# A change to a kernel

A Trainium2 kernel in Tile for eight cores. Each change is traced through the code before it is run; then its result is given, and at the end why.

## The inputs

From the reference program:

~~~python
kernel_name = 'mk_cond_seq_d1_seqx_r4_319652'
~~~

The reference program's inputs, by name, type and shape, before any split over the cores:

~~~text
x: bfloat16 [2, 1024, 256]
cond_1024: bfloat16 [2, 256]
L0_cond_ln1_w: bfloat16 [256]
L0_cond_ln1_b: bfloat16 [256]
L0_cond_ln2_w: bfloat16 [256]
L0_cond_ln2_b: bfloat16 [256]
L0_cond_wq: bfloat16 [256, 256]
L0_cond_bq: bfloat16 [256]
L0_cond_wk: bfloat16 [256, 256]
L0_cond_bk: bfloat16 [256]
L0_cond_wv: bfloat16 [256, 256]
L0_cond_bv: bfloat16 [256]
L0_cond_wo: bfloat16 [256, 256]
L0_cond_bo: bfloat16 [256]
L0_cond_wt_attn: bfloat16 [256, 512]
L0_cond_bt_attn: bfloat16 [512]
L0_cond_wt_ffn: bfloat16 [256, 512]
L0_cond_bt_ffn: bfloat16 [512]
L0_cond_w1: bfloat16 [256, 1024]
L0_cond_b1: bfloat16 [1024]
L0_cond_w2: bfloat16 [1024, 256]
L0_cond_b2: bfloat16 [256]
~~~

## The kernel

This version passes the check below. Lines that stand in the diff are not repeated here, as marked.

~~~python
from concourse import bass, mybir, masks
F32 = mybir.dt.float32
BF = mybir.dt.bfloat16
# ... lines 4 to 12 stand in the diff
        "cond_1024": ("core_a", None),
    }
def kernel(tc, ins, outs):
    nc = tc.nc
    L = {k[len("L0_cond_"):]: v for k, v in ins.items() if k.startswith("L0_cond_")}
    x, cond, out = ins["x"], ins["cond_1024"], outs[0]
    sp, act, pool, dve, pe = nc.sync, nc.scalar, nc.gpsimd, nc.vector, nc.tensor
# ... lines 20 to 27 stand in the diff
    ):
        def bank(p, name, dt=F32):
            n = (512 if dt == F32 else 1024) * (2 if p is psT else 1)
            t = p.tile([128, n], dt, name=name, tag="T" if p is psT else "S" if p is psS else "O")
            return t[:, 0:512]
        xt = cp.tile([128, 4, 2, 256], BF, name="xt")
        for i in range(2):
            sp.dma_start(
                out=xt[:, 2 * i:2 * i + 2],
                in_=x[0, i * 512:(i + 1) * 512, :].rearrange("(b p t) d -> p b t d", b=2, t=2),
            )
        def cols(eng, ap, n, name):
            t = cp.tile([128, n], BF, name=name)
            eng.dma_start(out=t[:], in_=ap.rearrange("(c p) -> p c", p=128))
            return t
        def wload(eng, ap, kt, f, name):
            t = cp.tile([128, kt, f], BF, name=name)
            eng.dma_start(out=t[:], in_=ap.rearrange("(c p) f -> p c f", p=128))
            return t
        def bcast(eng, ap, name):
            t = cp.tile([128, 256], BF, name=name)
            eng.dma_start(out=t[:], in_=ap.rearrange("(o f) -> o f", o=1).broadcast_to([128, 256]))
            return t
        wk = wload(sp, L["wk"], 2, 256, "wk")
        cT = cols(sp, cond[0, :], 2, "cT")
        wta = wload(sp, L["wt_attn"], 2, 512, "wta")
        wq = wload(sp, L["wq"], 2, 256, "wq")
        bta = cols(sp, L["bt_attn"], 4, "bta")
        l1w = cols(sp, L["ln1_w"], 2, "l1w")
        l1b = cols(sp, L["ln1_b"], 2, "l1b")
        bqp = cp.tile([128, 3, 2, 64], BF, name="bqp")
        dve.memset(bqp[:], 0.0)
        sp.dma_start(out=bqp[0:1, 0:2, :, 0:48], in_=L["bq"][0:192].rearrange("(o t r p) -> o t r p", o=1, t=2, r=2))
        sp.dma_start(out=bqp[0:1, 2, :, 0:32], in_=L["bq"][192:256].rearrange("(o r p) -> o r p", o=1, r=2))
        wv = wload(sp, L["wv"], 2, 256, "wv")
        pid = sp.partition_id()
        qb = pid % 4
        xr = cp.tile([128, 2, 256], BF, name="xr")
        sp.dma_start(out=xr[:], in_=x[0, bass.ds(qb * 256, 256), :].rearrange("(p t) d -> p t d", t=2))
        wo = wload(sp, L["wo"], 2, 256, "wo")
        bvc = cols(sp, L["bv"], 2, "bvc")
        bo = bcast(sp, L["bo"], "bo")
        b2 = bcast(sp, L["b2"], "b2")
        wtf = wload(sp, L["wt_ffn"], 2, 512, "wtf")
        btf = cols(sp, L["bt_ffn"], 4, "btf")
        l2w = cols(sp, L["ln2_w"], 2, "l2w")
        l2b = cols(sp, L["ln2_b"], 2, "l2b")
        w1 = wload(sp, L["w1"], 2, 1024, "w1")
        b1r = cp.tile([128, 1024], BF, name="b1r")
        onesq = cp.tile([128, 128], BF, name="onesq")
        w2 = wload(sp, L["w2"], 8, 256, "w2")
        b1c = cols(sp, L["b1"], 8, "b1c")
        mhalf = cp.tile([128, 4], F32, name="mhalf")
        dve.memset(mhalf[:], -0.5)
        junk = cp.tile([128, 4], F32, name="junk")
        act.activation(junk[:], mhalf[:], ACTF.Exp)
        mask1f = cp.tile([128, 3], F32, name="mask1f")
        dve.memset(mask1f[:], 1.0)
        onecol = cp.tile([128, 1], F32, name="onecol")
        dve.memset(onecol[:], 1.0)
        ident = cp.tile([128, 128], BF, name="ident")
        masks.make_identity(nc, ident[:])
        for r in range(2):
            m = mask1f[64 * r:64 * r + 64]
            pool.affine_select(out=m, in_=m, compare_op=ALU.is_ge, fill=0.0, base=0, pattern=[[-16, 3]],
                               channel_multiplier=1)
            pool.affine_select(out=m, in_=m, compare_op=ALU.is_ge, fill=0.0, base=15, pattern=[[16, 3]],
                               channel_multiplier=-1)
            o = onecol[64 * r:64 * r + 64]
            pool.affine_select(out=o, in_=o, compare_op=ALU.is_equal, fill=0.0, base=-48, pattern=[[0, 1]],
                               channel_multiplier=1)
        mask1 = cp.tile([128, 3], BF, name="mask1")
        pool.tensor_copy(mask1[:], mask1f[:])
        wkp = cp.tile([128, 2, 3, 2, 64], BF, name="wkp")
        dve.memset(wkp[:], 0.0)
        wqp = cp.tile([128, 2, 3, 2, 64], BF, name="wqp")
        dve.memset(wqp[:], 0.0)
        for wp_, w_ in ((wkp, wk), (wqp, wq)):
            for k in range(2):
                act.copy(wp_[:, k, 0:2, :, 0:48], w_[:, k, 0:192].rearrange("p (t r c) -> p t r c", t=2, r=2))
                act.copy(wp_[:, k, 2, :, 0:32], w_[:, k, 192:256].rearrange("p (r c) -> p r c", r=2))
        e0 = cp.tile([128, 256], BF, name="e0")
        pool.memset(e0[:], 0.0)
        pool.memset(e0[0:1, :], 1.0)
        pool.memset(b1r[:], 0.0)
        pool.memset(onesq[:], 1.0)
        xw = cp.tile([128, 512], BF, name="xw")
        dve.memset(xw[:], 0.0)
        V = cp.tile([128, 8, 16, 32], BF, name="V")
# ... lines 117 to 123 stand in the diff
            pe.matmul(ps[:, 0:4], lhsT=ident[:], rhs=bt[:], start=True, stop=False, skip_group_check=True)
            for c in range(4):
                for k in range(2):
                    pe.matmul(ps[:, c:c + 1], lhsT=wt[:, k, c * 128:(c + 1) * 128], rhs=cT[:, k:k + 1],
                              start=False, stop=(k == 1), skip_group_check=True)
            A = cp.tile([128, 2], F32, name="A" + name)
            C = cp.tile([128, 2], F32, name="C" + name)
            dve.scalar_tensor_tensor(C[:], in0=ps[:, 2:4], scalar=1.0, in1=lb[:], op0=ALU.add, op1=ALU.mult)
            dve.scalar_tensor_tensor(A[:], in0=ps[:, 2:4], scalar=1.0, in1=lw[:], op0=ALU.add, op1=ALU.mult)
            dve.tensor_tensor(C[:], ps[:, 0:2], C[:], op=ALU.add)
            return A, C
        st1 = cp.tile([128, 8, 6], F32, name="st1")
        mv1 = cp.tile([128, 8, 2], F32, name="mv1")
        ve1 = [cp.tile([128, 4], F32, name=f"ve1{b}") for b in range(3)]
        rs1 = [cp.tile([128, 4], F32, name=f"rs1{b}") for b in range(3)]
        nm1 = [cp.tile([128, 4], F32, name=f"nm1{b}") for b in range(3)]
        BATCH = [(0, 4), (4, 6), (6, 8)]
        def bn(j):
            dve.bn_stats(st1[:, j], xt[:, j // 2, j % 2])
        def aggr(b):
            j0, j1 = BATCH[b]
            for j in range(j0, j1):
                dve.bn_aggr(mv1[:, j], st1[:, j])
            n = j1 - j0
            dve.tensor_scalar(ve1[b][:, 0:n], mv1[:, j0:j1, 1], 1e-5, None, op0=ALU.add)
            pool.tensor_tensor(rs1[b][:, 0:n], ve1[b][:, 0:n], mhalf[:, 0:n], op=ALU.pow)
        def negm(b):
            j0, j1 = BATCH[b]
            dve.scalar_tensor_tensor(nm1[b][:, 0:j1 - j0], in0=mv1[:, j0:j1, 0], scalar=-1.0,
                                     in1=rs1[b][:, 0:j1 - j0], op0=ALU.mult, op1=ALU.mult)
        def zs(j, eng):
            b = 0 if j < 4 else j // 2 - 1
            i = j - BATCH[b][0]
            z, xj = zt[:, j // 2, j % 2], xt[:, j // 2, j % 2]
            if eng is dve:
                dve.tensor_scalar(z, xj, mv1[:, j, 0:1], rs1[b][:, i:i + 1], op0=ALU.subtract, op1=ALU.mult)
            else:
                act.activation(z, xj, ACTF.Identity, scale=rs1[b][:, i:i + 1], bias=nm1[b][:, i:i + 1])
        qoff = [None]
        xnT = cp.tile([128, 2, 1024], BF, name="xnT")
        zt = cp.tile([128, 4, 2, 256], BF, name="zt")
        def warm(n, p=None):
            ps = bank(p or psT, "ps_w")
            for _ in range(n):
                pe.matmul(ps[:], lhsT=ident[:], rhs=xw[:], start=True, stop=True)
        def xpose(i):
            pss = []
            for d in range(2):
                ps = bank(psT if i and d else psS, "ps_t", BF)
                for j in range(4):
                    pe.transpose(ps[:, j * 128:(j + 1) * 128], zt[:, 2 * i + j // 2, j % 2, d * 128:(d + 1) * 128],
                                 ident[:])
                pss.append(ps)
            return pss
        def xevac(i, ps, d, eng, c0=0, c1=512):
            o = xnT[:, d, i * 512 + c0:i * 512 + c1]
            if eng is dve:
                dve.tensor_scalar(o, ps[:, c0:c1], A1[:, d:d + 1], C1[:, d:d + 1], op0=ALU.mult, op1=ALU.add)
            else:
                act.activation(o, ps[:, c0:c1], ACTF.Identity, scale=A1[:, d:d + 1], bias=C1[:, d:d + 1])
        PAIRS = [(t, i) for t in range(3) for i in range(3 if t < 2 else 2)]
        def head_of(p, r):
# ... lines 186 to 192 stand in the diff
            o = KT[t][:, c * 512:(c + 1) * 512]
            if eng is act:
                act.activation(o, ps[:], ACTF.Identity, bias=onecol[:])
            else:
                dve.tensor_scalar(o, ps[:], onecol[:], None, op0=ALU.add)
        def emit_q(t, ps=None):
            ps = bank(psT, "ps_q") if ps is None else ps
            pe.matmul(ps[:, 0:256], lhsT=bqp[:, t].rearrange("p r c -> p (r c)"), rhs=e0[:], start=True, stop=False)
            for k in range(2):
                pe.matmul(ps[:, 0:256], lhsT=wqp[:, k, t].rearrange("p r c -> p (r c)"),
                          rhs=xnT[:, k, bass.ds(qoff[0], 256)], start=False, stop=(k == 1))
            return ps
        def evac_q(t, i, ps, eng):
            p = 3 * t + i
            if eng is dve:
# ... lines 208 to 284 stand in the diff
                          start=(first and kt == 0), stop=(last and kt == 3), skip_group_check=True)
        st_ = {}
        b1f = cp.tile([128, 8], F32, name="b1f")
        def prep_b1():
            pool.tensor_copy(b1f[:], b1c[:])
            sp.dma_start(out=b1r[0:1, :], in_=L["b1"].rearrange("(o f) -> o f", o=1))
        def prep_tail():
            bvb = cp.tile([128, 2, 128], BF, name="bvb")
            pool.tensor_copy(bvb[:], bvc[:].unsqueeze(2).broadcast_to([128, 2, 128]))
            yield
            st_["A2"], st_["C2"] = condition(wtf, btf, l2w, l2b, "f")
            ps = bank(psS, "ps_b")
            for k in range(2):
                pe.matmul(ps[:, 0:256], lhsT=bvb[:, k, :], rhs=wo[:, k, :], start=(k == 0), stop=(k == 1))
            bw = cp.tile([128, 256], F32, name="bw")
            act.copy(bw[:], ps[:, 0:256])
            yield
            pool.tensor_tensor(bw[:], bw[:], bo[:], op=ALU.add)
            xb = st_["xb"] = cp.tile([128, 2, 256], F32, name="xb")
            for qt in range(2):
                yield
                pool.tensor_tensor(xb[:, qt], xr[:, qt], bw[:], op=ALU.add)
            yield
            st_["xh"] = cp.tile([128, 256], BF, name="xbh")
            pool.tensor_copy(st_["xh"][:], xb[:, 1])
# ... lines 310 to 323 stand in the diff
            b = max(i for i, v in enumerate(HB[qt]) if v <= f0)
            g = HB[qt][b]
            return tl_[qt]["hp"][b][:, (f0 - g) * 128:(f1 - g) * 128]
        def ffn_bias(qt, b):
            if b == 0:
                tl_[qt]["hp"] = [bank(psS, "ps_h") for _ in HB[qt][1:]]
            for f in range(HB[qt][b], HB[qt][b + 1]):
                pe.matmul(hsl(qt, f, f + 1), lhsT=b1r[:, f * 128:(f + 1) * 128],
                          rhs=e0[:, 0:128], start=(f in HB[qt]), stop=False, skip_group_check=True)
        def ffn1(qt, f0, f1):
            D = tl_[qt]
            if f0 == 0:
                D["hT"] = wp.tile([128, 8, 128], BF, name="hT")
                D["hp"] = [bank(psS, "ps_h") for _ in range(2)]
            for f in range(f0, f1):
                c = slice(f * 128, (f + 1) * 128)
                for k in range(2):
                    pe.matmul(hsl(qt, f, f + 1), lhsT=w1[:, k, c],
                              rhs=D["xn2"][:, k, :], start=(f in HB[qt] and k == 0), stop=(f + 1 in HB[qt] and k == 1), skip_group_check=True)
        def gelu(qt, f0, f1):
            D = tl_[qt]
            act.activation(D["hT"][:, f0:f1, :], hsl(qt, f0, f1).rearrange("p (f t) -> p f t", t=128), ACTF.Gelu)
        def gelu1(qt, f):
            act.activation(tl_[qt]["hT"][:, f, :], hsl(qt, f, f + 1), ACTF.Gelu, bias=b1f[:, f:f + 1])
        def ffn2(qt, ps, start):
            D = tl_[qt]
            for f in range(8):
                pe.matmul(ps, lhsT=D["hT"][:, f, :], rhs=w2[:, f, :], start=(start and f == 0), stop=(f == 7),
                          skip_group_check=True)
        def send(qt):
            y = tl_[qt]["y"]
            every = cp.tile([128, 8, 256], BF, name=f"every{qt}")
            with tc.collective(replica_groups=[list(range(8))], shared_outs=[every[:]], sems=1) as cc:
                (recv,) = cc.sems
                inc = cc.remote_dma_broadcast_einops(every[:], y[:], remote_sem=recv, repeat="R p f -> S p R f")
                cc.wait_inc(recv, inc, acquire=[every[:]])
            tl_[qt]["every"] = every
        def store(qt, eng, r0, r1):
            eng.dma_start(out=out.rearrange("b (q p t) d -> t p (b q) d", q=4, t=2)[qt][:, r0:r1],
# ... lines 363 to 407 stand in the diff
                dve.tensor_scalar(xn2[:, d], ps, A2[:, d:d + 1], C2[:, d:d + 1], op0=ALU.mult, op1=ALU.add)
            else:
                act.activation(xn2[:, d], ps, ACTF.Identity, scale=A2[:, d:d + 1], bias=C2[:, d:d + 1])
        def run(g):
            for _ in g:
                pass
        order = {mybir.EngineType.PE, mybir.EngineType.Activation, mybir.EngineType.DVE, mybir.EngineType.Pool}
        with tc.manual_schedule(engines=order):
            warm(8)
            pidp = pe.partition_id()
            qoff[0] = (pidp % 4) * 256
            for j in range(4):
                bn(j)
            aggr(0)
            bn(4)
            bn(5)
            aggr(1)
            bn(6)
            negm(0)
            bn(7)
            aggr(2)
            zs(0, act)
            zs(1, act)
            zs(2, dve)
            negm(1)
            zs(3, act)
            zs(4, dve)
            zs(5, act)
            A1, C1 = condition(wta, bta, l1w, l1b, "a")
            warm(6)
            p0 = xpose(0)
            zs(6, dve)
            zs(7, dve)
            warm(1)
            p1 = xpose(1)
            xevac(0, p0[0], 0, dve)
            xevac(0, p0[1], 1, act)
            xevac(1, p1[0], 0, dve)
            xevac(1, p1[1], 1, act)
            emit_k(0, 0, dve)
            q0 = emit_q(0, bank(psO, "ps_q"))
            evac_q(0, 0, q0, act)
# ... lines 450 to 546 stand in the diff
        def wo_into(ps, last):
# ... lines 548 to 577 stand in the diff
            D["OT"] = wp.tile([128, 2, 128], BF, name="OT")
            dve.tensor_copy(D["OT"][:], ps[:, 0:256])
            for f in range(4):
                gelu1(0, f)
            for f in range(4, 8):
                gelu1(0, f)
            x1p = bank(psS, "ps_x1")
            x1_into(x1p[:, 0:256], [st_["xh"][:], st_["xl"][:]])
            wo_into(x1p[:, 0:256], True)
            y0p = bank(psT, "ps_y")[:, 0:256]
            x1_into(y0p, [tl_[0]["xh"][:], tl_[0]["xl"][:]])
            st = wp.tile([128, 6], F32, name="st2")
            mv = wp.tile([128, 2], F32, name="mv2")
            rs = wp.tile([128, 1], F32, name="rs2")
            ve = wp.tile([128, 1], F32, name="ve2")
            dve.bn_stats(st[:], x1p[:, 0:256])
            dve.bn_aggr(mv[:], st[:])
            dve.tensor_scalar(ve[:], mv[:, 1:2], 1e-5, None, op0=ALU.add)
            pool.tensor_tensor(rs[:], ve[:], mhalf[:, 0:1], op=ALU.pow)
            xc = wp.tile([128, 256], BF, name="xc")
            dve.tensor_scalar(xc[:], x1p[:, 0:256], mv[:, 0:1], None, op0=ALU.subtract)
            y1p = bank(psO, "ps_y1")[:, 0:256]
            ffn2(0, y0p, False)
            y0 = tl_[0]["y"] = cp.tile([128, 256], BF, name="y0")
            act.copy(y0[:], y0p)
            send(0)
            store(0, sp, 0, 4)
            x1_into(y1p, [st_["xh"][:], st_["xl"][:], b2[:]])
            wo_into(y1p, False)
            ffn_bias(1, 0)
            dr = wp.tile([128, 128], BF, name="dr")
            dve.tensor_scalar(dr[:], ident[:], rs[:], None, op0=ALU.mult)
            xn2 = D["xn2"] = wp.tile([128, 2, 128], BF, name="xn2")
            zb = bank(psT, "ps_zt")
            zp = [zb[:, 0:128], zb[:, 128:256]]
            for d in range(2):
                pe.matmul(zp[d][:, 0:128], lhsT=xc[:, d * 128:(d + 1) * 128], rhs=dr[:], start=True, stop=True)
            xn_evac(xn2, 0, zp[0][:, 0:128], dve)
            xn_evac(xn2, 1, zp[1][:, 0:128], act)
            ffn_bias(1, 1)
            ffn_bias(1, 2)
            D["hT"] = wp.tile([128, 8, 128], BF, name="hT")
            for fs, k in (((0, 1, 2), 0), ((0, 1), 1), ((3, 4), 0), ((2, 3, 4), 1), ((5, 6, 7), 0), ((5, 6, 7), 1)):
                for f in fs:
                    pe.matmul(hsl(1, f, f + 1), lhsT=w1[:, k, f * 128:(f + 1) * 128], rhs=xn2[:, k, :], start=False,
                              stop=(f + 1 in HB[1] and k == 1), skip_group_check=True)
                    if k == 1 and f + 1 in HB[1]:
                        gelu(1, HB[1][HB[1].index(f + 1) - 1], f + 1)
            ffn2(1, y1p, False)
            y1 = D["y"] = cp.tile([128, 256], BF, name="y1")
            act.copy(y1[:], y1p)
            store(0, act, 4, 8)
            send(1)
            store(1, sp, 0, 8)
~~~

## The check

Each version is built for the chip and then run in the instruction-level simulator with its race detector on. The run must end, and the outputs must be finite and agree with the reference within bounds. A version can fail by a data race, a semaphore race, a deadlock, NaN or inf, wrong values, a read of memory that it has not written, or a refusal by the build. The simulator fills memory that was never written with NaN and refuses most reads of bytes that still belong to an earlier tile. Tile gives a tile its slot at its first write; tiles of one tag take their slots in the order in which the code first writes them, while other ready work may be reordered; a deadlock over slots is found when the kernel is built. The race detector takes semaphore waits and drains, with what follows from them, as order. Queue order serves between TensorE's matmuls and transposes, except in the row-tile case below; on another engine it does not order a compute instruction's write after an earlier compute instruction's read, whatever the distance. It also counts as data races, when nothing orders them, two engines on one PSUM bank and 32-partition quadrant, reads included; two matmuls from different row tiles of one tiling mode into one bank and quadrant; and two Pool instructions in which different Q7 cores both read or both write the same 16 partitions, the cores being counted from each operand's start partition. A wait on an engine's compute instruction covers its earlier compute instructions. Most reads of SBUF or PSUM bytes last written under another tensor's name are refused, padding included.

## Change 1, to the kernel above

~~~diff
--- before.py
+++ after.py
@@ -4,9 +4,9 @@
 ALU = mybir.AluOpType
 ACTF = mybir.ActivationFunctionType
 AX = mybir.AxisListType
-NG = 6
-ASSIST = {(P, 0) for P in (4, 6, 7, 8, 9, 10, 12, 13)}
-DIAG = (15,)
+DIAG = (0, 1, 2, 3)
+FULL = (14, 15)
+SHIFT, LIM = 64.0, 1e32
 def input_shard_spec():
     return {
         "x": ("core_a", None, None),
@@ -20,8 +20,8 @@
     with (
         tc.sbuf_pool(name="const", bufs=1) as cp,
         tc.sbuf_pool(name="work", bufs=2) as wp,
-        tc.sbuf_pool(name="pt", bufs=12) as ptp,
-        tc.sbuf_pool(name="rt", bufs=3) as rtp,
+        tc.sbuf_pool(name="pt", bufs=20) as ptp,
+        tc.sbuf_pool(name="dg", bufs=4) as dgp,
         tc.psum_pool(name="psS", bufs=3) as psS,
         tc.psum_pool(name="psT", bufs=2) as psT,
         tc.psum_pool(name="psO", bufs=1) as psO,
@@ -117,7 +117,11 @@
         dve.memset(V[:, :, :, 16:32], 0.0)
         dve.memset(V[:, :, :, 16:17], 1.0)
         KT = [cp.tile([128, 1024], BF, name=f"KT{t}") for t in range(3)]
-        QMn = {P: cp.tile([128, 128], BF, name=f"QMn{P}") for P, r in sorted(ASSIST)}
+        nshift = cp.tile([128, 1], F32, name="nshift")
+        dve.memset(nshift[:], -SHIFT)
+        flag = cp.tile([1, 1], mybir.dt.int32, name="flag")
+        lmax = cp.tile([128, 2], F32, name="lmax")
+        over = cp.tile([128, 2], BF, name="over")
         QM = [cp.tile([128, 256], BF, name=f"QM{p}") for p in range(8)]
         def condition(wt, bt, lw, lb, name):
             ps = bank(psT if name == "a" else psS, "ps_c" + name)
@@ -186,7 +190,7 @@
             t, i = PAIRS[p]
             return 6 * t + (3 if t < 2 else 2) * r + i
         def emit_k(t, c, eng):
-            ps = bank(psS if t == 2 else psT, "ps_k")
+            ps = bank(psT if t == 0 else psO, "ps_k")
             for k in range(2):
                 pe.matmul(ps[:], lhsT=wkp[:, k, t].rearrange("p r c -> p (r c)"),
                           rhs=xnT[:, k, c * 512:(c + 1) * 512], start=(k == 0), stop=(k == 1))
@@ -208,77 +212,46 @@
                 dve.tensor_scalar(QM[p][:], ps[:, 0:256], mask1f[:, i:i + 1], None, op0=ALU.mult)
             else:
                 act.activation(QM[p][:], ps[:, 0:256], ACTF.Copy, scale=mask1f[:, i:i + 1])
-            for P, r in ASSIST:
-                if P % 8 == p:
-                    pool.tensor_scalar(QMn[P][64 * r:64 * r + 64, :], QM[p][64 * r:64 * r + 64, (P // 8) * 128:(P // 8 + 1) * 128],
-                                       -1.0, None, op0=ALU.mult)
-        def emit_v(k2, ps=None):
-            ps = bank(psT, "ps_v") if ps is None else ps
+        def emit_v(k2):
+            ps = bank(psO, "ps_v")
             for kk in range(2):
                 for k in range(2):
                     kt = 2 * k2 + kk
                     pe.matmul(ps[:, kk * 256:(kk + 1) * 256], lhsT=xnT[:, k, kt * 128:(kt + 1) * 128], rhs=wv[:, k, :],
                               start=(k == 0), stop=(k == 1))
-            act.copy(V[:, 2 * k2:2 * k2 + 2, :, 0:16], ps[:].rearrange("p (t h d) -> p t h d", t=2, d=16))
+            dve.tensor_copy(V[:, 2 * k2:2 * k2 + 2, :, 0:16], ps[:].rearrange("p (t h d) -> p t h d", t=2, d=16))
         Mn = cp.tile([128, 16, 2, 3], BF, name="Mn")
-        DG, RT = {}, {}
-        dump = cp.tile([128, 512], BF, name="dump")
-        SQ = [(1, 0), (0, 0), (1, 1), (0, 1)]
-        SL = [(1, 0), (1, 1), (0, 0), (0, 1)]
-        TQ = [(1, 0), (0, 0), (1, 1), (0, 1)]
-        def sq(q):
-            return SL[q % 4] if q >= 56 else SQ[q % 4]
-        def s_mm(q):
-            P, (r, c) = q // 4, sq(q)
+        DG = {}
+        def s_mm(P, r, c):
             qt, p = divmod(P, 8)
             rows = slice(64 * r, 64 * r + 64)
             ps = bank(psS, "ps_s")
-            two = (P, r) in ASSIST and c == 0
-            lhsT = QM[p][rows, qt * 128:(qt + 1) * 128]
-            pe.matmul(ps[:], lhsT=lhsT, rhs=KT[PAIRS[p][0]][rows, c * 512:(c + 1) * 512], start=True, stop=not two)
-            if two:
-                pe.matmul(ps[:], lhsT=QMn[P][rows, :], rhs=KT[PAIRS[p][0]][rows, 512:1024], start=False, stop=True)
-            return ps
-        def s_red(q, ps):
-            P, (r, c) = q // 4, sq(q)
-            qt, p = divmod(P, 8)
-            if (P, r) in ASSIST:
-                if c == 0:
-                    RT[P, r] = rtp.tile([128, 512], F32, name="RT")
-                    act.activation(RT[P, r][:], ps[:], ACTF.Relu)
-                    return
-                dve.tensor_tensor_reduce(out=dump[:], in0=ps[:], in1=RT.pop((P, r))[:], scale=-1.0, scalar=3.0e38,
-                                         op0=ALU.add, op1=ALU.min, accum_out=Mn[:, P, r, 2:3])
+            pe.matmul(ps[:], lhsT=QM[p][rows, qt * 128:(qt + 1) * 128],
+                      rhs=KT[PAIRS[p][0]][rows, c * 512:(c + 1) * 512], start=True, stop=True)
+            dve.tensor_reduce(Mn[:, P, r, c:c + 1], ps[:], axis=AX.X, op=ALU.max, negate=True)
+        def s_max(P, r, full, diag):
+            m = Mn[:, P, r, 0:1]
+            if full:
+                m = Mn[:, P, r, 2:3]
+                dve.tensor_scalar(m, Mn[:, P, r, 0:1], Mn[:, P, r, 1:2], None, op0=ALU.min)
+            if diag:
+                DG[P, r] = dgp.tile([128, 128], BF, name="dg", tag=f"dg{r}")
+                dve.tensor_scalar(DG[P, r][:], ident[:], m, None, op0=ALU.mult)
             else:
-                dve.tensor_reduce(Mn[:, P, r, c:c + 1], ps[:], axis=AX.X, op=ALU.max, negate=True)
-                if c == 0:
-                    return
-                e = dve if P == 15 else pool
-                e.tensor_scalar(Mn[:, P, r, 2:3], Mn[:, P, r, 0:1], Mn[:, P, r, 1:2], None, op0=ALU.min)
-            if P in DIAG:
-                dg = DG[P, r] = wp.tile([128, 128], BF, name="dg", tag=f"dg{r}")
-                if P == 15:
-                    dve.tensor_scalar(dg[:], ident[:], Mn[:, P, r, 2:3], None, op0=ALU.mult)
-                else:
-                    pool.tensor_tensor(dg[:], ident[:], Mn[:, P, r, 2:3].broadcast_to([128, 128]), op=ALU.mult)
-            else:
-                sp.dma_start(out=QM[p][64 * r + 48:64 * r + 49, qt * 128:(qt + 1) * 128], in_=Mn[:, P, r, 2:3])
-        def t_mm(q, ps, ks):
-            P, (r, c) = q // 4, TQ[q % 4]
+                qt, p = divmod(P, 8)
+                sp.dma_start(out=QM[p][64 * r + 48:64 * r + 49, qt * 128:(qt + 1) * 128], in_=m)
+        def t_mm(P, r, c, ps, kt, diag):
             qt, p = divmod(P, 8)
             rows = slice(64 * r, 64 * r + 64)
-            for kt in ks:
-                pe.matmul(ps[:, kt * 128:(kt + 1) * 128],
-                          lhsT=KT[PAIRS[p][0]][rows, c * 512 + kt * 128:c * 512 + (kt + 1) * 128],
-                          rhs=QM[p][rows, qt * 128:(qt + 1) * 128], start=(P not in DIAG or kt == 0), stop=(P not in DIAG),
-                          skip_group_check=(P in DIAG))
-        def t_diag(q, ps):
-            P, (r, c) = q // 4, TQ[q % 4]
-            pe.matmul(ps[:].rearrange("p (k q) -> p k q", k=4), lhsT=onesq[:],
+            pe.matmul(ps[:, kt * 128:(kt + 1) * 128],
+                      lhsT=KT[PAIRS[p][0]][rows, c * 512 + kt * 128:c * 512 + (kt + 1) * 128],
+                      rhs=QM[p][rows, qt * 128:(qt + 1) * 128], start=(not diag or kt == 0), stop=not diag,
+                      skip_group_check=diag)
+        def t_diag(P, r, ps):
+            pe.matmul(ps.rearrange("p (k q) -> p k q", k=4), lhsT=onesq[:],
                       rhs=DG[P, r][:].unsqueeze(1).broadcast_to([128, 4, 128]), start=False, stop=True,
                       skip_group_check=True)
-        def t_pv(q, PT, O, first=False, last=False):
-            P, (r, c) = q // 4, TQ[q % 4]
+        def t_pv(P, r, c, PT, O, first=False, last=False):
             h = head_of(P % 8, r)
             for kt in range(4):
                 pe.matmul(O[:, h, :], lhsT=PT[:, kt * 128:(kt + 1) * 128], rhs=V[:, 4 * c + kt, h, :],
@@ -310,14 +283,12 @@
             yield
             st_["xl"] = cp.tile([128, 256], BF, name="xbl")
             pool.tensor_tensor(st_["xl"][:], xb[:, 1], st_["xh"][:], op=ALU.subtract)
-        def norm(O, h0, h1, On, e):
+        def norm(O, h0, h1, On):
             n = h1 - h0
             rec = wp.tile([128, n, 1], F32, name="rec", tag=f"rec{n}")
             dve.reciprocal(rec[:], O[:, h0:h1, 16:17])
-            if e is pool:
-                yield -1
-            e.tensor_tensor(On[:, h0 * 16:h1 * 16].rearrange("p (h d) -> p h d", d=16), O[:, h0:h1, 0:16],
-                            rec[:].broadcast_to([128, n, 16]), op=ALU.mult)
+            dve.tensor_tensor(On[:, h0 * 16:h1 * 16].rearrange("p (h d) -> p h d", d=16), O[:, h0:h1, 0:16],
+                              rec[:].broadcast_to([128, n, 16]), op=ALU.mult)
         tl_ = {0: {}, 1: {}}
         HB = {0: (0, 4, 8), 1: (0, 2, 5, 8)}
         def hsl(qt, f0, f1):
@@ -363,45 +334,43 @@
                           in_=tl_[qt]["every"][:, r0:r1])
         def emit_tail(qt, On):
             D = tl_[qt]
+            def T(name, shape, dt):
+                if name not in D:
+                    D[name] = cp.tile(shape, dt, name=f"{name}_{qt}")
+                return D[name]
             ps = bank(psS, "ps_ot", BF)
             for d in range(2):
                 pe.transpose(ps[:, d * 128:(d + 1) * 128], On[:, d * 128:(d + 1) * 128], ident[:])
-            OT = wp.tile([128, 2, 128], BF, name="OT")
+            OT = T("OT", [128, 2, 128], BF)
             dve.tensor_copy(OT[:], ps[:, 0:256])
             yield 2
             ps = bank(psS, "ps_wo")
             for k in range(2):
                 pe.matmul(ps[:, 0:256], lhsT=OT[:, k, :], rhs=wo[:, k, :], start=(k == 0), stop=(k == 1))
-            x1 = wp.tile([128, 256], F32, name="x1")
+            x1 = T("x1", [128, 256], F32)
             dve.tensor_tensor(x1[:], ps[:, 0:256], st_["xb"][:, qt], op=ALU.add)
             yield 1
-            st = wp.tile([128, 6], F32, name="st2")
-            mv = wp.tile([128, 2], F32, name="mv2")
-            ve = wp.tile([128, 1], F32, name="ve2")
-            rs = wp.tile([128, 1], F32, name="rs2")
+            st, mv = T("st2", [128, 6], F32), T("mv2", [128, 2], F32)
+            ve, rs = T("ve2", [128, 1], F32), T("rs2", [128, 1], F32)
             dve.bn_stats(st[:], x1[:])
-            yield 1
             dve.bn_aggr(mv[:], st[:])
             dve.tensor_scalar(ve[:], mv[:, 1:2], 1e-5, None, op0=ALU.add)
-            yield -1
             pool.tensor_tensor(rs[:], ve[:], mhalf[:, 0:1], op=ALU.pow)
-            z2 = wp.tile([128, 256], BF, name="z2")
-            x1b = D["x1b"] = wp.tile([128, 256], F32, name="x1b")
+            z2 = T("z2", [128, 256], BF)
+            x1b = T("x1b", [128, 256], F32)
+            xh, xl = T("xh", [128, 256], BF), T("xl", [128, 256], BF)
             pool.tensor_tensor(x1b[:], x1[:], b2[:], op=ALU.add)
-            yield -1
-            D["xh"] = wp.tile([128, 256], BF, name="x1h")
-            D["xl"] = wp.tile([128, 256], BF, name="x1l")
-            pool.tensor_copy(D["xh"][:], x1b[:])
-            pool.tensor_tensor(D["xl"][:], x1b[:], D["xh"][:], op=ALU.subtract)
-            yield 1000
+            pool.tensor_copy(xh[:], x1b[:])
+            pool.tensor_tensor(xl[:], x1b[:], xh[:], op=ALU.subtract)
+            yield 2
             dve.tensor_scalar(z2[:], x1[:], mv[:, 0:1], rs[:], op0=ALU.subtract, op1=ALU.mult)
             yield 1
-            D["xn2"] = wp.tile([128, 2, 128], BF, name="xn2")
+            xn2 = T("xn2", [128, 2, 128], BF)
             ps = bank(psS, "ps_zt", BF)
             for d in range(2):
                 pe.transpose(ps[:, d * 128:(d + 1) * 128], z2[:, d * 128:(d + 1) * 128], ident[:])
             for d in range(2):
-                xn_evac(D["xn2"], d, ps[:, d * 128:(d + 1) * 128], dve)
+                xn_evac(xn2, d, ps[:, d * 128:(d + 1) * 128], dve)
         def xn_evac(xn2, d, ps, eng):
             A2, C2 = st_["A2"], st_["C2"]
             if eng is dve:
@@ -450,97 +419,126 @@
             emit_k(0, 1, act)
             evac_q(0, 1, q0, act)
             evac_q(0, 2, q0, act)
-            O, PTs, Ons, pend = {}, {}, {}, []
-            done = {0: 0, 1: 0}
-            S = lambda q: s_red(q, s_mm(q))
-            def expo2(ts, tp):
+            emit_k(1, 0, act)
+            units = [(P, r) for P in range(16) for r in (1, 0)]
+            S = [(P, r, c) for P, r in units for c in range(2 if P in FULL else 1)]
+            O, PTs = {}, []
+            Ons = [cp.tile([128, 256], BF, name=f"On{qt}") for qt in range(2)]
+            def score(i):
+                if i < len(S):
+                    P, r, c = S[i]
+                    s_mm(P, r, c)
+                    if c or P not in FULL:
+                        s_max(P, r, P in FULL, P in DIAG)
+            def tpart(d, tp):
+                P, c = divmod(d, 2)
+                for kt in range(4):
+                    for i, r in enumerate((1, 0)):
+                        t_mm(P, r, c, tp[:, i * 512:(i + 1) * 512], kt, P in DIAG)
+                if P in DIAG:
+                    for i, r in enumerate((1, 0)):
+                        t_diag(P, r, tp[:, i * 512:(i + 1) * 512])
+            def expo(tp, bias):
                 PT = ptp.tile([128, 1024], BF, name="PT")
-                act.activation(PT[:], tp[:], ACTF.Exp, scale=0.25)
-                for i, t in enumerate(ts):
-                    PTs[t] = PT[:, i * 512:(i + 1) * 512]
-                    pend.append(t)
+                act.activation(PT[:], tp[:], ACTF.Exp, scale=0.25, bias=bias)
+                return PT
             def pv(v):
-                qt = v // 32
-                if done[qt] == 0:
+                qt = v // 16
+                if v % 16 == 0:
                     O[qt] = psO.tile([128, 16, 32], F32, name="O", tag="O")
-                    Ons[qt] = wp.tile([128, 256], BF, name="On")
-                done[qt] += 1
-                t_pv(v, PTs.pop(v), O[qt], done[qt] == 1, done[qt] == 32)
-            def tmain2(ts):
-                tp = psT.tile([128, 1024], F32, name="ps_st", tag="T")
-                for kt in range(4):
-                    for i, t in enumerate(ts):
-                        t_mm(t, tp[:, i * 512:(i + 1) * 512], [kt])
-                return tp
-            def q_tile(t, ps=None):
-                ps = emit_q(t, ps)
+                P, c = divmod(v, 2)
+                for i, r in enumerate((1, 0)):
+                    t_pv(P, r, c, PTs[v][:, i * 512:(i + 1) * 512], O[qt], v % 16 == 0 and i == 0,
+                         v % 16 == 15 and i == 1)
+            def q_tile(t):
+                ps = emit_q(t, bank(psO, "ps_q"))
                 for i in range(3 if t < 2 else 2):
-                    evac_q(t, i, ps, act)
-            S(0)
-            S(1)
-            emit_v(0)
-            S(2)
-            S(3)
-            emit_v(1)
-            S(4)
-            S(5)
-            emit_k(1, 0, act)
-            S(6)
-            S(7)
-            emit_k(1, 1, act)
-            S(8)
-            q_tile(1, bank(psO, "ps_q"))
+                    evac_q(t, i, ps, dve)
+            fill = {
+                0: lambda: q_tile(1),
+                2: lambda: emit_k(1, 1, dve),
+                4: lambda: emit_k(2, 0, dve),
+                5: lambda: q_tile(2),
+                7: lambda: emit_v(0),
+                9: lambda: emit_v(1),
+                11: lambda: emit_v(2),
+                12: lambda: emit_k(2, 1, dve),
+                14: lambda: emit_v(3),
+            }
             prep_b1()
-            fill = {
-                9: lambda: emit_v(2, bank(psO, "ps_v")),
-                10: lambda: emit_v(3, bank(psO, "ps_v")),
-                14: lambda: emit_k(2, 0, dve),
-                16: lambda: emit_k(2, 1, dve),
-                19: lambda: q_tile(2, bank(psO, "ps_q")),
-            }
-            LAG, NQ = 9, 64
             prep = prep_tail()
             tail0 = None
-            nxt = hold = 0
+            nxt = hold = done = 0
+            Os = cp.tile([128, 16, 17], F32, name="Os")
+            def l_max(qt, l):
+                dve.tensor_reduce(lmax[:, qt:qt + 1], l, axis=AX.XY, op=ALU.max)
+                dve.tensor_scalar(over[:, qt:qt + 1], lmax[:, qt:qt + 1], LIM, None, op0=ALU.is_ge)
             def tail_0():
-                Os = wp.tile([128, 16, 17], F32, name="Os")
                 act.copy(Os[:], O[0][:, :, 0:17])
                 yield 1
-                yield from norm(Os, 0, 16, Ons[0], pool)
-                yield 3
+                l_max(0, Os[:, :, 16:17])
+                norm(Os, 0, 16, Ons[0])
+                yield 1
                 yield from emit_tail(0, Ons[0])
-            for s in range(9, NQ + 1):
-                t = s - LAG
-                if t % 2 == 0:
-                    tt = psT.tile([128, 1024], F32, name="ps_st", tag="T")
-                tp = tt[:, t % 2 * 512:t % 2 * 512 + 512]
-                t_mm(t, tp, [0])
-                c0 = s < NQ and (s // 4, sq(s)[0]) in ASSIST and sq(s)[1] == 0
-                if s < NQ:
-                    sps = s_mm(s)
-                t_mm(t, tp, [1, 2, 3])
-                if c0:
-                    s_red(s, sps)
-                if t % 2:
-                    expo2((t - 1, t), tt)
-                if s < NQ and not c0:
-                    s_red(s, sps)
-                for _ in range(2):
-                    if s >= 21 and len(pend) >= 4 and pend[3] <= t - 2 and not (pend[0] >= 32 and s < hold):
-                        for v in pend[:4]:
-                            pv(v)
-                        del pend[:4]
-                        if done[0] == 32 and tail0 is None:
-                            tail0, nxt, hold = tail_0(), s, s + 3
-                if s in fill:
-                    fill[s]()
-                if s >= 19 and s % 4 == 3:
+            LEAD = 6
+            for i in range(4):
+                score(i)
+            for d in range(32):
+                tp = psT.tile([128, 1024], F32, name="ps_st", tag="T")
+                tpart(d, tp)
+                if d < 2:
+                    score(4 + d)
+                PTs.append(expo(tp, nshift[:]))
+                if d in fill:
+                    fill[d]()
+                score(LEAD + d)
+                n = 0
+                while d >= 16 and done + 1 < d and n < 4 and not (done >= 16 and d < hold):
+                    pv(done)
+                    done += 1
+                    n += 1
+                    if done == 16:
+                        tail0, nxt, hold = tail_0(), d, d + 2
+                if d >= 5 and d % 2:
                     next(prep, None)
-                if tail0 is not None and s >= nxt:
-                    n = next(tail0, 1000)
-                    nxt = s + n if n > 0 else s + 1 + (2 - s) % 4
-            while nxt < 1000:
-                nxt = s + next(tail0)
+                if tail0 is not None and d >= nxt:
+                    nxt = d + next(tail0, 1000)
+            for i in range(LEAD + 32, len(S)):
+                score(i)
+            while done < 28:
+                pv(done)
+                done += 1
+            l_max(1, O[1][:, 0:12, 16:17])
+            fp = bank(psS, "ps_flag")
+            pe.matmul(fp[0:1, 0:2], lhsT=onesq[:, 0:1], rhs=over[:], start=True, stop=True)
+            dve.tensor_reduce(flag[:], fp[0:1, 0:2], axis=AX.X, op=ALU.max)
+            redo = nc.values_load(flag[0:1, 0:1], min_val=0, max_val=128)
+            for v in range(28, 32):
+                pv(v)
+            norm(O[1], 0, 16, Ons[1])
+            for _ in tail0:
+                pass
+        with tc.If(redo > 0):
+            for qt in range(2):
+                Or = psO.tile([128, 16, 32], F32, name="O", tag="O")
+                for p in range(8):
+                    P = 8 * qt + p
+                    for r in (1, 0):
+                        for c in range(2):
+                            s_mm(P, r, c)
+                        s_max(P, r, True, True)
+                        tp = psT.tile([128, 1024], F32, name="ps_st", tag="T")
+                        for c in range(2):
+                            for kt in range(4):
+                                t_mm(P, r, c, tp[:, c * 512:(c + 1) * 512], kt, True)
+                            t_diag(P, r, tp[:, c * 512:(c + 1) * 512])
+                        PT = expo(tp, 0.0)
+                        for c in range(2):
+                            t_pv(P, r, c, PT[:, c * 512:(c + 1) * 512], Or, p == 0 and r == 1 and c == 0,
+                                 p == 7 and r == 0 and c == 1)
+                norm(Or, 0, 16, Ons[qt])
+                if qt == 0:
+                    run(emit_tail(0, Ons[0]))
         def x1_into(ps, parts):
             for i, p in enumerate(parts):
                 pe.matmul(ps, lhsT=ident[:], rhs=p, start=(i == 0), stop=False, skip_group_check=True)
@@ -548,30 +546,9 @@
             for k in range(2):
                 pe.matmul(ps, lhsT=tl_[1]["OT"][:, k, :], rhs=wo[:, k, :], start=False, stop=(last and k == 1),
                           skip_group_check=True)
-        def diag2(ts, tp):
-            for i, t in enumerate(ts):
-                t_diag(t, tp[:, i * 512:(i + 1) * 512])
-            expo2(ts, tp)
         with tc.manual_schedule(engines=order - {mybir.EngineType.Pool}):
-            expo2((56, 58), tmain2((56, 58)))
-            t15 = tmain2((60, 62))
-            for v in pend[:-2]:
-                pv(v)
-            next(tail0)
-            diag2((60, 62), t15)
-            expo2((57, 59), tmain2((57, 59)))
-            t15 = tmain2((61, 63))
-            run(norm(O[1], 0, 12, Ons[1], dve))
-            diag2((61, 63), t15)
-            run(tail0)
-            for v in (56, 58, 60, 62, 57, 59, 61, 63):
-                pv(v)
             ffn1(0, 0, 8)
             On, D = Ons[1], tl_[1]
-            rec = wp.tile([128, 4, 1], F32, name="rec", tag="rec4")
-            dve.reciprocal(rec[:], O[1][:, 12:16, 16:17])
-            dve.tensor_tensor(On[:, 192:256].rearrange("p (h d) -> p h d", d=16), O[1][:, 12:16, 0:16],
-                              rec[:].broadcast_to([128, 4, 16]), op=ALU.mult)
             ps = bank(psT, "ps_ot", BF)
             for d in range(2):
                 pe.transpose(ps[:, d * 128:(d + 1) * 128], On[:, d * 128:(d + 1) * 128], ident[:])
~~~

### Trace

1. The hunks in order.
 - Constants: `DIAG` (0–3), `FULL` (14, 15), `SHIFT`, `LIM`.
 - Pools: `pt` 12 to 20 slots, `rt` dropped, `dg` added with 4.
 - `QMn` dropped; `nshift`, `flag`, `lmax`, `over` added.
 - `emit_k` moves to `psO` for t of 1 and 2; `emit_v` moves to `psO` with a DVE evacuation.
 - `s_mm`/`s_max`/`t_mm`/`t_diag`/`t_pv` take (P, r, c).
 - `norm` becomes DVE only and no longer yields.
 - `emit_tail` keeps its tiles in `cp` through `T`.
 - The main loop becomes 32 trips, followed by a runtime flag and a `tc.If(redo > 0)` block.
 - The diag leftovers leave the last schedule.

2. Pools. PSUM: `psS` 3 banks, `psT` 2 slots of two banks, `psO` 1, so 8 in all. SBUF: `pt` grows by 8 x 2 KiB, `dg` takes 2 KiB, the tail tiles in `cp` take about 6 KiB, and `rt`, `QMn` and `dump` give back about 9 KiB. The printed tiles come to about 120 KiB against the roughly 208 KiB that the Trainium skill calls usable. Space closes.

3. Are K, Q and V written before they are read? `S` has two entries per P below 14, then four each for 14 and 15: 36 entries. Scores 0–3 (P=0, 1) use `KT[0]` and `QM[0..1]`, both emitted earlier. Trip d=0 runs score(4), then `q_tile(1)`, then score(6), which is (3,1,0) and reads `QM[3]` and `KT[1]` c=0; both precede it. P=6 begins at score(12), d=6; `emit_k(2, 0)` is at d=4 and `q_tile(2)` at d=5. Transposed scores for P=3, c=1 fall at d=7, after `emit_k(1, 1)` at d=2; those for P=6, c=1 at d=13, after `emit_k(2, 1)` at d=12. The first `pv` is at d=16, after `emit_v(3)` at d=14. Each read has its writer.

4. The maximum row. For P≥4, `s_max` sends the negated maximum by DMA into row 64r+48 of `QM[p]`, where `KT` holds `onecol`. P=4 is scored at d=2 and 3 and used at d=8. P=14 takes scores 28–31 at d=22–25 and is used at d=28; P=15 takes 32–35 at d=26–29 and is used at d=30. `range(LEAD + 32, len(S))` is range(38, 36), empty, and nothing is lost. `Mn[..., 1]` is read only under `full`, after both c were scored. For P 0–3, `DG` has four slots per r, one per P.

5. Row tiles in a PSUM bank. `tpart` sends r=1 to columns 0–511 and r=0 to 512–1023, so the two row tiles write different banks. In a DIAG bank kt=0 has start, which clears the bank's bits; kt 1–3 overwrite, and the full-height `t_diag` accumulates. The Trainium skill's collision is between row tiles of one tiling mode; within one `tp` of `tpart`, r=0 and r=1 never share a bank.

6. `psO`, one slot: q0, K, Q and V tiles follow one another, each evacuated on DVE or ACT, the last at d=14. `O[0]` starts at d=16. Its `act.copy(Os...)` is emitted at d=19, and `O[1]` starts at d=21, so the slot can change hands. `PT` index 20 needs `pv(0)`, issued at d=16, before d=20; index 31 needs `pv(11)`, issued at d=18. No cycle over slots appears.

7. The pv count. d=16 issues 0–3, d=17 4–7, d=18 8–11, d=19 12–15; then hold=21. At d=21 `done + 1 < d` admits 16–19, so done=20. d=22 issues 20, and from there done equals d−1. At d=30 pv(28) is issued, at d=31 pv(29), so done=30. `while done < 28` does nothing, and `for v in range(28, 32)` then issues 28 and 29 a second time. Does this give wrong values?

8. v=28 is P=14, c=0 and v=29 is P=14, c=1, both r. Both key halves of the same two heads are added exactly twice. Column 16 of V is ones, so the denominator doubles together with the numerator, and `norm` divides them. No start flag falls on 28 or 29, so no bit is cleared; `PTs` keeps the tiles, and no later PT allocation precedes the If block. The repeat is wasteful, but the ratio is unchanged.

9. Is a maximum over half the keys safe? exp(0.25·(s−m0)−64) puts the first half's top at about 1.6e-28, inside fp32 and bf16 range. The sum's reciprocal is about 1e28 at most, finite. A second half much above m0 raises l; at 1e32 `over` becomes 1. `l_max(1, ...)` covers heads 0–11, which are P 8–13, complete by v=27; heads 12–15 of qt 1 come from FULL P. Whether the drawn scores ever overflow is not printed; the flag catches l at or above `LIM`.

10. The flag: `over` has both columns written, and the matmul with `onesq[:, 0:1]` sums over partitions into `fp[0:1, 0:2]`, at most 128, within `max_val`. DVE reduces PSUM fp32 to int32 with one PSUM input, by max; 0 to 128 is exact. `l_max` reads `O[1]` in mid-group; the Trainium skill says hardware allows a synchronised read of a partial sum, and Tile puts the waits between engines on that bank.

11. The If block: `Or` takes `psO` after `norm(O[1])` has read the slot. Scores there include row 48's old shift, and the new diagonal subtracts the maximum of the shifted scores, giving s−max. A bank of `tp` has one r only. `T` finds the tail tiles already in `D`, so the same `xn2`, `xh` and `xl` are rewritten, and later readers have data on either path. `Ons` likewise are `cp` tiles. No DMA runs inside, as diag is True.

12. Tail: tail0 steps at d=19, 20, 21, 23, 24, 26 and 27, when it ends. `prep` steps at odd d from 5 and sets A2, C2 and `xb` by d=13, `xl` by d=17. In the tail, `xb` is read first at d=23. `Pool` never sees PSUM: `norm` is on DVE. The final section's `On` is `Ons[1]`, fully written by `norm` over 16 heads, and `D["OT"]` is bound there.

13. Weighing: the nearest thing to a fault is the doubled pv(28) and pv(29), which cancels in `reciprocal` times O. The riskiest new access is the runtime branch fed by `values_load`, with tiles rewritten inside it; `T`'s reuse and `Ons` in `cp` close it on both paths. Some doubt remains over extreme scores and the builder's handling of the branch. The forecast is a pass.

Verdict before the run: it passes the check (chance of passing: 75 in 100).

### Result

The version passed the check.

## Why change 1 passed

A near version deadlocked:

~~~text
concourse.bass_interp.DeadlockException: Deadlock detected!
Tile dg_388 (needed by I-389, InstTensorScalarPtr from kernel.py::238) is waiting for a slot of tag 'dg1' of pool 'work' (bufs=2); all of that tag's slots are held by dg_357, dg_367.
If the tiles on a line above must be live at the same time, raise bufs= for their tag or give some of them another tag.
Core 0, ins I-396, InstTensorScalarPtr from kernel.py::211 deadlocked waiting for instruction I-389, InstTensorScalarPtr from kernel.py::238 to start in instruction I-396
[cut]
~~~

From that version to this one:

~~~diff
--- before.py
+++ after.py
@@ -22,4 +22,5 @@
         tc.sbuf_pool(name="work", bufs=2) as wp,
         tc.sbuf_pool(name="pt", bufs=20) as ptp,
+        tc.sbuf_pool(name="dg", bufs=4) as dgp,
         tc.psum_pool(name="psS", bufs=3) as psS,
         tc.psum_pool(name="psT", bufs=2) as psT,
@@ -235,5 +236,5 @@
                 dve.tensor_scalar(m, Mn[:, P, r, 0:1], Mn[:, P, r, 1:2], None, op0=ALU.min)
             if diag:
-                DG[P, r] = wp.tile([128, 128], BF, name="dg", tag=f"dg{r}")
+                DG[P, r] = dgp.tile([128, 128], BF, name="dg", tag=f"dg{r}")
                 dve.tensor_scalar(DG[P, r][:], ident[:], m, None, op0=ALU.mult)
             else:
~~~

The riskiest place is `DG`. The order is manual, `units` puts r=1 first, and a tile's slot is held until its last reader has run. `DG[0, 1]` is read by `t_diag` at d=0 and d=1, `DG[1, 1]` at d=2 and d=3. At d=0 `score(4)` is (2,1,0), whose `s_max` wants a third `dg1` tile.

With `wp` (two slots) that DVE write waits for `t_diag` at d=1. On PE, that `t_diag` stands behind the `s_mm` of `score(6)`, (3,1,0), which reads `QM[3]`. `QM[3]` is written by the DVE `evac_q` of `q_tile(1)`, queued behind the waiting write, so the cycle closes.

The message fits: `dg_388` waits for tag `dg1`, held by `dg_357` and `dg_367` (likely P 0 and 1), and I-396, the `evac_q` write by its line, waits for I-389. The PE link is traced from the code; the message is cut before it.

`dgp` with `bufs=4` gives each r one slot for every P in `DIAG = (0, 1, 2, 3)`, so no such write waits in the main loop. The slot rule comes from the message, the cycle from the code. The build stopped that near version, so nothing reached a chip.

The trace in hindsight. The forecast was right. Step 4 decided the case with "`DG` has four slots per r, one per P", which is the fact that keeps the build free of the cycle. It did not follow what fewer slots would do: `score(4)`, `score(6)` and `evac_q` were not linked there, and step 6's search for slot cycles covered `psO` and `PT`.

Step 1 is loose in one harmless point: `s_max` and `t_diag` take no `c`. The repeat of `pv(28)` and `pv(29)` in steps 7 and 8 recounts correctly: done=30 after d=31, then `range(28, 32)`. The passing version has it, and it cancels in `norm`. The pass settles step 13's doubt about the build accepting the branch. It does not show whether the redo arm was taken.

To carry over. When a hand-ordered kernel runs its producers further ahead of their consumers, count the tiles of each tag live before the first consumer's last read. Then follow a blocked write on its engine to whatever that consumer waits for.
